# A change to a kernel

A Trainium2 kernel in raw Bass. Each change is traced through the code before it is run; then its result is given, and at the end why.

## The inputs

From the reference program:

~~~python
kernel_name = 'mk_gnn_preln_d2_gnn_r32_90ac50'
~~~

The reference program's inputs, by name, type and shape:

~~~text
x: float32 [3125, 128]
src: int32 [50000]
dst: int32 [50000]
L0_gnn_W1: float32 [256, 256]
L0_gnn_b1: float32 [256]
L0_gnn_W2: float32 [512, 128]
L0_gnn_b2: float32 [128]
L1_gnn_W_l0: float32 [256, 128]
L1_gnn_b_l0: float32 [256]
L1_gnn_W_r0: float32 [256, 128]
L1_gnn_W_l1: float32 [256, 256]
L1_gnn_b_l1: float32 [256]
L1_gnn_W_r1: float32 [256, 256]
L1_gnn_W_lin1: float32 [256, 256]
L1_gnn_b_lin1: float32 [256]
L1_gnn_W_lin2: float32 [128, 256]
L1_gnn_b_lin2: float32 [128]
~~~

## The kernel

This version passes the check below. Parts that the changes do not touch are left out, as marked.

~~~python
from contextlib import ExitStack
import concourse.bass as bass
from concourse import mybir
F32 = mybir.dt.float32
F16 = mybir.dt.float16
I32 = mybir.dt.int32
ALU = mybir.AluOpType
ACT = mybir.ActivationFunctionType
AX = mybir.AxisListType.X
ds = bass.ds
N = 3125
E = 50000
D = 128
H = 256
P = 125
S = N // P
ER = 125
EC = E // ER
WD = 5
NWIN = N // WD
KEY = 128
WKEY = WD * S * KEY
CAP = 128
GW = 4
QG = NWIN // P
DIV_M, DIV_S = 4195, 19
C = 500
NFULL = N // C
NCH = NFULL + 1
BANK = 512
NW = 14
HALVES = {True: ((0, 2), (2, 4)), False: ((0, 1),)}
LN_SCALE = 4096.0
# ... lines 34 to 39 stand in the diff
def width(full):
    return C if full else N - NFULL * C
def sage_program(nc, x, src, dst, W1, b1, W2, b2, Wl0, bl0, Wr0, Wl1, bl1, Wr1, Wa, ba, Wb, bb, out):
    ctx = ExitStack()
    with ctx:
        def sb(name, cols, dt=F32):
            return ctx.enter_context(nc.sbuf_tensor(name, [128, cols], dt))
        sems = {}
        def sem(name):
            if name not in sems:
                sems[name] = ctx.enter_context(nc.semaphore(name))
            return sems[name]
        def over(t, at, cols, dt):
            n = cols * (2 if dt == F16 else 4) // 2
            v = t[:, at // 2:at // 2 + n]
            return v if dt == F16 else v.bitcast(dt)
        key_d = nc.dram_tensor("key_d", [E + ER * 2], F32, kind="Internal").ap()
# ... lines 57 to 60 left out
        hs_d1 = nc.dram_tensor("hs_d1", [N, 2 * D], F16, kind="Internal").ap()
        hs_d2 = nc.dram_tensor("hs_d2", [N, 2 * D], F16, kind="Internal").ap()
        hs_d3 = nc.dram_tensor("hs_d3", [N, 2 * D], F16, kind="Internal").ap()
        hs_d4 = nc.dram_tensor("hs_d4", [N, 2 * H], F16, kind="Internal").ap()
        adj = sb("adj", S * N + 1, F16)
        hs_a = sb("hs_a", S * 2 * D, F16)
        hs_b = sb("hs_b", S * 2 * H, F16)
        wts = sb("wts", 1024)
        invc = sb("invc", C)
        aggT = sb("aggT", 2 * C)
        actT = sb("actT", 2 * C)
        zT = sb("zT", C)
        identf = sb("identf", 128)
        identh = sb("identh", 128, F16)
        st = sb("st", 24)
        iota = sb("iota", P * GW, F16)
        col = sb("col", 40)
        ps = ctx.enter_context(nc.psum_tensor("ps", [128, 8 * BANK], F32))
        def bank(i, cols=BANK, rows=128):
            return ps[0:rows, i * BANK:i * BANK + cols]
        b1c, b2c, bl0c, bl1c, bac, bbc = (col[:, 0:2], col[:, 2:3], col[:, 3:5], col[:, 5:7], col[:, 7:9], col[:, 9:10])
        s3, is3, b3s = col[:, 10:12], col[:, 12:14], col[:, 14:16]
# ... lines 83 to 89 stand in the diff
        bndz = col[:, 26:27]
        mhalf = col[:, 28:32]
        o = [0]
        def lay(cols, dt):
            at = o[0]
            o[0] += (cols * (2 if dt == F16 else 4) + 63) // 64 * 64
            return over(adj, at, cols, dt)
# ... lines 97 to 117 stand in the diff
        iota5 = lay(C, F16)[0:ER]
        zeros = lay(C, F16)[0:ER]
        onesh = lay(128, F16)[0:ER]
        oh = lay(C, F16)[0:ER]
# ... lines 122 to 127 stand in the diff
        by_window = lambda t: t.rearrange("p (v w) -> p v w", w=GW)
        ohp = [by_window(over(hs_b, up + 2560 + 1024 * i, P * GW, F16)) for i in range(4)]
        ohn = [by_window(over(hs_b, up + 6656 + 1024 * i, P * GW, F16)) for i in range(4)]
        iota4 = by_window(iota)
        selfT = over(hs_b, up + 10752, C, F32)
        xin, yc, sqb, x1b = (over(hs_b, up + 2048 * i, 4 * D, F32)[0:P] for i in range(4))
        selfc = over(hs_b, up + 8192, C, F32)
        bns = over(hs_b, up + 10240, 4 * 6, F32)[0:P]
        mv = over(hs_b, up + 10368, 4 * 2, F32)[0:P]
        w4 = over(hs_a, 0, 1792, F32)
        x1in = over(hs_a, 7168, 4 * D, F32)[0:P]
        outb = over(hs_a, 9216, 4 * D, F32)[0:P]
        w1v = wts[:, 0:512].rearrange("p (k o) -> p k o", k=2)
        w2v = wts[:, 512:1024].rearrange("p (k o) -> p k o", k=4)
        ha = hs_a[0:P]
# ... lines 143 to 150 stand in the diff
            return v[:, :, part, :]
        class Link:
            def __init__(self, eng, name, base=0):
                self.eng, self.sem, self.base, self.n = eng, sem(name), base, 0
            def __call__(self, ins):
                self.n += 1
                ins.then_inc(self.sem, 1)
                self.eng.wait_ge(self.sem, self.base + self.n)
        def wait_past(eng, name, value):
            if not isinstance(value, int) or value > 0:
                eng.wait_ge(sem(name), value)
        def chunks(eng, emit):
            emit(0, True)
# ... lines 164 to 195 stand in the diff
            lk(last)
            if in_loop:
                lk.eng.sem_inc(sem(p + "stats_seen"), 1)
            for t in range(T):
                last = nc.vector.bn_aggr(mean_var[:, 2 * t:2 * t + 2], stats[:, 6 * t:6 * t + 6])
            lk(last)
            mv2 = tiles(mean_var[:, 0:2 * T], 2)
            nc.vector.tensor_scalar(out_v, mv2[:, :, 1], 1e-5, LN_SCALE ** -2, ALU.add, ALU.mult).then_inc(sem(p + "var"), 1)
            nc.vector.tensor_tensor(tiles(XC[:, 0:T * D], D), tiles(X[:, 0:T * D], D),
                                    mv2[:, :, 0:1].to_broadcast([P, T, D]), ALU.subtract).then_inc(sem(p + "centred"), 1)
        block = ctx.enter_context(nc.Block())
        h0v = ha.rearrange("p (t k d) -> p t k d", k=2, d=D)
        WN = {"l0": (0, 1, 2), "r0": (256, 1, 2), "l1": (512, 2, 2), "r1": (1024, 2, 2), "a": (1536, 2, 2), "b": (2048, 2, 1)}
        def sp_layers(sp, slow):
            if not slow:
                sp.wait_ge(sem("inverse"), 1)
                with nc.allow_non_contiguous_dma(reason="runs of 5 inverse degrees"):
                    sp.dma_start(inv_d.rearrange("(g q j) -> q g j", q=P, j=WD),
                                 deg.rearrange("q (g j) -> q g j", j=WD)).then_inc(sem("inv_out"), 16)
            else:
                def store_inv(c, full):
                    sp.wait_ge(sem("sd_inv"), c + 1)
                    sp.dma_start(inv_d[ds(c * C, width(full))].rearrange("(o e) -> o e", o=1),
                                 invc[0:1, 0:width(full)]).then_inc(sem("inv_out"), 16)
                    sp.wait_ge(sem("inv_out"), 16 * c + 16)
                    sp.sem_inc(sem("inv_out_seen"), 1)
                chunks(sp, store_inv)
            ninv = NCH if slow else 1
            sp.wait_ge(sem("inv_out"), 16 * ninv)
# ... lines 225 to 237 left out
            sp.wait_ge(sem("n_low"), 1)
# ... lines 239 to 249 left out
            sp.dma_start(wts[:, 0:512], wt_d[:, 0:512]).then_inc(sem("w0_in"), 16)
# ... lines 251 to 255 left out
            def load_x(c, full):
                sp.dma_start(tiles(xin[:, 0:width(full) // P * D], D),
                             x[ds(c * C, width(full)), :].rearrange("(t p) d -> p t d", p=P)).then_inc(sem("p2_x"), 16)
# ... lines 259 to 261 left out
            def step2(c, full, nxt):
# ... lines 263 to 270 left out
                sp.dma_start(x1_d[ds(c * C, width(full)), :].rearrange("(t p) d -> p t d", p=P),
                             tiles(x1b[:, 0:width(full) // P * D], D)).then_inc(sem("p2_x1_out"), 16)
# ... lines 273 to 294 left out
            def step4(c, full, nxt):
# ... lines 296 to 299 left out
                sp.dma_start(out[ds(c * C, width(full)), :].rearrange("(t p) d -> p t d", p=P),
                             tiles(outb[:, 0:width(full) // P * D], D)).then_inc(sem("p4_out"), 16)
# ... lines 302 to 305 left out
        def branch(eng, layers):
            eng.wait_ge(sem("flag"), 1)
# ... lines 308 to 312 left out
        def pool_layers(pool, slow):
# ... lines 314 to 318 left out
            def gathers(ph, hd, w, c):
                with pool.Fori(0, EC) as j:
                    u = c * EC + j
                    pool.wait_ge(sem(f"p{ph}_edge"), 2 * u + 2)
                    pool.sem_inc(sem(f"p{ph}_edge_seen"), 1)
                    pool.indirect_dma_start(gbuf[:, 0:2 * w], None, hd,
                                            bass.IndirectOffsetOnAxis(idx, 0)).then_inc(sem(f"p{ph}_gathered"), 16)
# ... lines 326 to 336 left out
            def rstd2(c, full):
                nt = width(full) // P
                pool.wait_ge(sem("p2_var"), c + 1)
                nc.gpsimd.tensor_tensor(st[0:P, 16:16 + nt], st[0:P, 12:12 + nt], mhalf[0:P, 0:nt], ALU.pow).then_inc(sem("p2_rstd"), 1)
# ... lines 341 to 344 left out
        def dve_slow(dve, ph, c):
            with dve.Fori(0, EC) as j:
# ... lines 347 to 349 left out
                nc.vector.tensor_scalar(oh, iota5, dstrel[:, ds(j, 1)], None, ALU.is_equal).then_inc(sem(f"p{ph}_edge"), 1)
            dve.wait_ge(sem(f"p{ph}_edge"), 2 * EC * (c + 1))
            Link(dve, f"dve_slow{ph}", c)(nc.vector.tensor_scalar(dstrel, dstrel, float(-C), None, ALU.add))
        def pe_slow(pe, ph, c, full, accs, w):
# ... lines 354 to 356 left out
            with pe.Fori(0, EC) as j:
                u = c * EC + j
# ... lines 359 to 369 left out
        def dve_layers(dve, slow):
            if slow:
                dve.wait_ge(sem("slow_consts"), 3)
                dve.sem_inc(sem("p0_edge_used"), 1)
                Link(dve, "dve_s0")(nc.vector.tensor_copy(dstrel, dstf))
                def degrees(c, full):
                    n = width(full)
                    lk = Link(dve, "dve_s1", c)
                    dve_slow(dve, 0, c)
                    dve.wait_ge(sem("p0_agg"), c + 1)
                    wait_past(dve, "inv_out", 16 * c)
                    lk(nc.vector.tensor_scalar(invc[:, 0:n], bank(2, n), 1.0, None, ALU.max))
                    nc.vector.reciprocal(invc[:, 0:n], invc[:, 0:n]).then_inc(sem("sd_inv"), 1)
                chunks(dve, degrees)
            def slow_reset(ph):
                if slow:
                    dve.sem_inc(sem(f"p{ph}_edge_used"), 1)
                    Link(dve, f"dve_s{ph + 1}")(nc.vector.tensor_copy(dstrel, dstf))
            def group(g, slot, full, wait):
# ... lines 389 to 391 left out
                for oh, key in ((ohp[slot], kp), (ohn[slot], kn)):
                    last = nc.vector.tensor_tensor(oh[:, :, 0:nw], iota4[:, :, 0:nw],
                                                   key[:, ds(win, nw)].unsqueeze(1).to_broadcast([128, P, nw]), ALU.is_equal)
# ... lines 395 to 398 left out
                    group(c * S + i, i - 1, full, c * S + i - 3)
            def build_rest(c, full):
                group(c * S + 3, 2, full, c * S)
                with dve.Fori(0, (S - 4) // 3) as h:
# ... lines 403 to 408 stand in the diff
                dve.wait_ge(sem("p1_agg"), c + 1)
                wait_past(dve, "p1_h1", 2 * c)
                nc.vector.tensor_tensor(aggT[:, 0:n], bank(2, n), invc[:, 0:n], ALU.mult).then_inc(sem("p1_agg_out"), 1)
            def self_out(c, full):
# ... lines 413 to 415 left out
                nc.vector.tensor_scalar(selfT[:, 0:n], bank(7, n), b2c, None, ALU.add).then_inc(sem("p1_self"), 1)
            def low(c, full):
                nt = width(full) // P
                dve.wait_ge(sem("p1_high"), c + 1)
                nc.vector.tensor_tensor(hs_write(hbz, c, full, 1, D), tiles(bank(3, nt * D, P), D),
                                        hs_write(hbz, c, full, 0, D), ALU.subtract).then_inc(sem("p1_low"), 1)
            def slow1(c, full):
# ... lines 423 to 425 left out
                low(c, full)
            def step1(c, full, nxt, first=False, second=False):
                if nxt is not None:
                    build_first(c + 1, nxt)
                if not first:
                    agg_out(c - 1, True)
                    if not second:
                        low(c - 2, True)
# ... lines 434 to 436 left out
                    self_out(c - 1, True)
            slow_reset(1)
            if slow:
                chunks(dve, slow1)
# ... lines 441 to 446 stand in the diff
                    step1(c, True, True)
                step1(NFULL - 1, True, False)
                step1(NFULL, False, None)
                agg_out(NFULL, False)
                low(NFULL - 1, True)
                self_out(NFULL, False)
                low(NFULL, False)
            slow_reset(2)
            dve.wait_ge(sem("p1_self_out"), 16 * NCH)
            def step2(c, full):
                n = width(full)
                nt = n // P
                lk = Link(dve, "dve2", 3 * c)
                if slow:
                    dve_slow(dve, 2, c)
                o2 = aggT[:, 0:n]
# ... lines 463 to 465 left out
                nc.vector.scalar_tensor_tensor(o2, ps[:, ds(c * BANK, n)], izs, invc[:, 0:n], ALU.mult, ALU.mult).then_inc(sem("p2_agg_out"), 1)
                dve.wait_ge(sem("p2_agg_out"), c + 1)
                dve.wait_ge(sem("p2_self"), 16 * c + 16)
                nc.vector.tensor_tensor(o2, o2, selfc[:, 0:n], ALU.add).then_inc(sem("p2_sum"), 1)
                bc = lambda a: a.unsqueeze(2).to_broadcast([P, nt, D])
                v = lambda t: tiles(t[:, 0:nt * D], D)
                m, sm, ls = st[0:P, 0:nt], st[0:P, 4:4 + nt], st[0:P, 8:8 + nt]
                y = tiles(bank(7, nt * D, P), D)
                dve.wait_ge(sem("p2_turned"), c + 1)
                lk(nc.vector.tensor_reduce(m, y, AX, ALU.max))
                nc.vector.tensor_tensor(v(yc), y, bc(m), ALU.subtract).then_inc(sem("p2_shifted"), 1)
# ... lines 477 to 479 left out
                nc.vector.tensor_tensor(v(x1b), v(xin), v(yc), ALU.add).then_inc(sem("p2_x_used"), 1)
                dve.wait_ge(sem("p2_exp"), c + 1)
                nc.vector.tensor_reduce(sm, v(sqb), AX, ALU.add).then_inc(sem("p2_expsum"), 1)
                dve.wait_ge(sem("p2_lse"), c + 1)
                dve.wait_ge(sem("p2_x_used"), c + 1)
                nc.vector.tensor_tensor(v(x1b), v(x1b), bc(ls), ALU.subtract).then_inc(sem("p2_x1"), 1)
                dve.wait_ge(sem("p2_x1"), c + 1)
                dve.sem_inc(sem("p2_x1_seen"), 1)
                ln_stats(lk, x1b, yc, nt, bns, mv, st[0:P, 12:12 + nt], "p2_", in_loop=True)
                dve.wait_ge(sem("p2_high"), c + 1)
                nc.vector.tensor_tensor(hs_write(ha, c, full, 1, D), v(sqb), hs_write(ha, c, full, 0, D),
                                        ALU.subtract).then_inc(sem("p2_low"), 1)
# ... lines 492 to 494 left out
            def step3(c, full):
# ... lines 496 to 502 left out
                nc.vector.tensor_tensor(aggT[:, 0:n], bank(2, n), invc[:, 0:n], ALU.mult).then_inc(sem("p3_agg_out"), 1)
                for k, (t0, t1) in enumerate(HALVES[full]):
                    dve.wait_ge(sem("p3_high"), 2 * c + k + 1)
                    nc.vector.tensor_tensor(hs_write(hbz, c, full, 1, H)[:, t0:t1], tiles(bank(6 + k, (t1 - t0) * H, P), H),
                                            hs_write(hbz, c, full, 0, H)[:, t0:t1], ALU.subtract).then_inc(sem("p3_low"), 1)
            chunks(dve, step3)
            slow_reset(4)
            def step4(c, full):
# ... lines 511 to 516 left out
                for h in range(2):
                    dve.wait_ge(sem("p4_agg"), 2 * c + h + 1)
                    nc.vector.tensor_tensor(aggT[:, h * C:h * C + n], bank(h, n), invc[:, 0:n], ALU.mult).then_inc(sem("p4_agg_out"), 1)
# ... lines 520 to 522 left out
                nc.vector.tensor_tensor(outb[:, 0:nt * D], bank(3, nt * D, P), x1in[:, 0:nt * D], ALU.add).then_inc(sem("p4_sum"), 1)
            chunks(dve, step4)
        def act_layers(act, slow):
            def build(c, full, a, b):
                nd = C // S if full else WD
                def group(g, k):
                    act.wait_ge(sem("counted"), g + 1)
                    at = g * (C // S) if full else NFULL * C + (g - NFULL * S) * WD
                    v = adj[0:P, 0:S * N].rearrange("p (t n) -> p t n", n=N)
                    nc.scalar.activation(v[:, :, ds(at, nd)], bank(k, nd * S, P).rearrange("p (d t) -> p t d", t=S),
                                         ACT.Copy).then_inc(sem("evicted"), 1)
# ... lines 534 to 538 left out
            def h0_turned(c, full):
# ... lines 540 to 542 left out
                nc.scalar.activation(aggT[:, C:C + n], bank(6, n), ACT.Copy).then_inc(sem("p1_h0T"), 1)
            def relu(c, full):
                n = width(full)
                wait_past(act, "p1_selfs", c)
                for m in range(2):
                    act.wait_ge(sem("p1_h1"), 2 * c + m + 1)
                    nc.scalar.activation(actT[:, m * C:m * C + n], bank(4 + m, n), ACT.Relu, bias=b1c[:, m:m + 1]).then_inc(sem("p1_relu"), 1)
            def z_out(c, full):
# ... lines 551 to 553 left out
                nc.scalar.activation(zT[:, 0:n], bank(6, n), ACT.Identity, scale=zs).then_inc(sem("p1_zT"), 1)
            def high(c, full):
                nt = width(full) // P
                act.wait_ge(sem("p1_turned"), c + 1)
                nc.scalar.activation(hs_write(hbz, c, full, 0, D), tiles(bank(3, nt * D, P), D), ACT.Copy).then_inc(sem("p1_high"), 1)
            def whole(c, full):
                for part in (h0_turned, relu, z_out, high):
                    part(c, full)
            def step1(c, full, nxt, first=False, second=False):
                if not first:
                    h0_turned(c - 1, True)
                    if not second:
                        high(c - 2, True)
                for part, a, b in ((relu, 0, CUT1), (z_out, CUT1, CUT2), (None, CUT2, S - 1)):
                    if nxt is not None:
                        build(c + 1, nxt, a, b)
                    if part and not first:
                        part(c - 1, True)
# ... lines 572 to 580 stand in the diff
                step1(1, True, True, second=True)
                with act.Fori(2, NFULL - 1) as c:
                    step1(c, True, True)
                step1(NFULL - 1, True, False)
                step1(NFULL, False, None)
                high(NFULL - 1, True)
                whole(NFULL, False)
            def step2(c, full):
# ... lines 589 to 596 left out
                for t in range(nt):
                    last = nc.scalar.activation(sqb[:, t * D:(t + 1) * D], yc[:, t * D:(t + 1) * D], ACT.Relu,
                                                scale=st[0:P, 16 + t:17 + t])
                last.then_inc(sem("p2_relu"), 1)
                act.wait_ge(sem("p2_relu"), c + 1)
                nc.scalar.activation(hs_write(ha, c, full, 0, D), tiles(v(sqb), D), ACT.Copy).then_inc(sem("p2_high"), 1)
            chunks(act, step2)
            act.wait_ge(sem("p2_x1_out"), 16 * NCH)
            def step3(c, full):
# ... lines 606 to 609 left out
                nc.scalar.activation(aggT[:, C:C + n], bank(3, n), ACT.Copy).then_inc(sem("p3_ownT"), 1)
                wait_past(act, "p3_turned", 2 * c)
                for m in range(2):
                    act.wait_ge(sem("p3_h3"), 2 * c + m + 1)
                    nc.scalar.activation(actT[:, m * C:m * C + n], bank(4 + m, n), ACT.Relu, bias=b3s[:, m:m + 1],
                                         scale=s3[:, m:m + 1]).then_inc(sem("p3_relu"), 1)
                for k, (t0, t1) in enumerate(HALVES[full]):
                    act.wait_ge(sem("p3_turned"), 2 * c + k + 1)
                    nc.scalar.activation(hs_write(hbz, c, full, 0, H)[:, t0:t1], tiles(bank(6 + k, (t1 - t0) * H, P), H),
                                         ACT.Copy).then_inc(sem("p3_high"), 1)
            chunks(act, step3)
            h3T = wts[:, 0:2 * C]
            def step4(c, full):
                n = width(full)
                for m in range(2):
# ... lines 625 to 627 left out
                    nc.scalar.activation(h3T[:, m * C:m * C + n], bank(2 + m, n), ACT.Copy).then_inc(sem("p4_ownT"), 1)
                for m in range(2):
                    act.wait_ge(sem("p4_h4"), 2 * c + m + 1)
                    nc.scalar.activation(actT[:, m * C:m * C + n], bank(4 + m, n), ACT.Relu, bias=bl1c[:, m:m + 1]).then_inc(sem("p4_relu"), 1)
                for m in range(2):
                    act.wait_ge(sem("p4_lin1"), 2 * c + m + 1)
                    nc.scalar.activation(aggT[:, m * C:m * C + n], bank(6 + m, n), ACT.Relu, bias=bac[:, m:m + 1]).then_inc(sem("p4_relu2"), 1)
                act.wait_ge(sem("p4_lin2"), c + 1)
                nc.scalar.activation(h3T[:, 0:n], bank(2, n), ACT.Identity, bias=bbc).then_inc(sem("p4_lin2T"), 1)
            chunks(act, step4)
        def pe_layers(pe, slow):
# ... lines 639 to 674 left out
            def hidden1(c, full):
# ... lines 676 to 679 left out
                for m in range(2):
                    dense(4 + m, n, [(w1v[:, 0, m * 128:m * 128 + 128], aggT[:, C:C + n]),
                                     (w1v[:, 1, m * 128:m * 128 + 128], aggT[:, 0:n])]).then_inc(sem("p1_h1"), 1)
            def second1(c, full):
                n = width(full)
                pe.wait_ge(sem("p1_relu"), 2 * c + 2)
                dense(6, n, [(w2v[:, 2 + m, :], actT[:, m * C:m * C + n]) for m in range(2)]).then_inc(sem("p1_zm"), 1)
                wait_past(pe, "p1_self", c)
                dense(7, n, [(w2v[:, m, :], actT[:, m * C:m * C + n]) for m in range(2)]).then_inc(sem("p1_selfs"), 1)
# ... lines 689 to 728 left out
            pe.wait_ge(sem("n_low"), 1)
            pe.wait_ge(sem("w1_scaled"), 1)
# ... lines 731 to 796 left out
            def hidden3(c, full):
# ... lines 798 to 801 left out
                for m in range(2):
                    dense(4 + m, n, [(wts[:, 256 + m * 128:384 + m * 128], aggT[:, C:C + n]),
                                     (wts[:, m * 128:m * 128 + 128], aggT[:, 0:n])]).then_inc(sem("p3_h3"), 1)
            def turn3(c, full):
                pe.wait_ge(sem("p3_relu"), 2 * c + 2)
                wait_past(pe, "p3_low", 2 * c)
                for k, (t0, t1) in enumerate(HALVES[full]):
                    for t in range(t0, t1):
                        for m in range(2):
                            at = ((t - t0) * 2 + m) * 128
                            last = nc.tensor.transpose(bank(6 + k, 4 * D, P)[:, at:at + 128],
                                                       actT[:, m * C + t * P:m * C + (t + 1) * P], identf[:])
# ... lines 814 to 820 left out
            h3T = wts[:, 0:2 * C]
            def own4(c, full):
                wait_past(pe, "p4_lin2T", c)
                own(hbz, H, 0, 2, c, full).then_inc(sem("p4_own"), 1)
                wait_past(pe, "p4_sum", c)
                own(hbz, H, 1, 3, c, full).then_inc(sem("p4_own"), 1)
            def hidden4(c, full):
# ... lines 828 to 832 left out
                for m in range(2):
                    o = slice(m * 128, m * 128 + 128)
                    dense(4 + m, n, [(r1v[:, 0, o], h3T[:, 0:n]), (r1v[:, 1, o], h3T[:, C:C + n]),
                                     (l1v[:, 0, o], aggT[:, 0:n]), (l1v[:, 1, o], aggT[:, C:C + n])]).then_inc(sem("p4_h4"), 1)
            def lin1(c, full):
# ... lines 838 to 840 left out
                for m in range(2):
                    o = slice(m * 128, m * 128 + 128)
                    dense(6 + m, n, [(av[:, k, o], actT[:, k * C:k * C + n]) for k in range(2)]).then_inc(sem("p4_lin1"), 1)
            def lin2(c, full):
                n = width(full)
                pe.wait_ge(sem("p4_relu2"), 2 * c + 2)
                dense(2, n, [(bv[:, k, :], aggT[:, k * C:k * C + n]) for k in range(2)]).then_inc(sem("p4_lin2"), 1)
            def turn4(c, full):
                pe.wait_ge(sem("p4_lin2T"), c + 1)
                for t in range(width(full) // P):
                    last = nc.tensor.transpose(bank(3, 4 * D, P)[:, t * D:(t + 1) * D], h3T[:, t * P:(t + 1) * P], identf[:])
                last.then_inc(sem("p4_turned"), 1)
            staged(4, [(fixed(0), hbz, H, 0), (fixed(1), hbz, H, 1)],
# ... lines 854 to 856 left out
                for part in (own4, hidden4, lin1, lin2, turn4):
                    part(NFULL, False)
        @block.sync
# ... lines 860 to 881 stand in the diff
        @block.gpsimd
        def _(pool):
            nc.gpsimd.memset(identf[:], 0.0).then_inc(sem("pool"), 1)
            nc.gpsimd.memset(identh[:], 0.0).then_inc(sem("pool"), 1)
# ... lines 886 to 892 stand in the diff
                nc.gpsimd.affine_select(out=t[:], in_=t[:], compare_op=ALU.not_equal, fill=1.0, base=0,
                                        pattern=[[-1, 128]], channel_multiplier=1).then_inc(sem("ident"), 1)
            nc.gpsimd.iota(thr, [[WD * P, QG]], base=0, channel_multiplier=WD,
                           allow_small_or_imprecise_dtypes=True).then_inc(sem("iota"), 1)
            nc.gpsimd.iota(iota4, [[1, P], [0, GW]], base=0, channel_multiplier=0,
                           allow_small_or_imprecise_dtypes=True).then_inc(sem("iota"), 1)
            pool.wait_ge(sem("rowi"), 1)
            pool.wait_ge(sem("key_out"), 32)
# ... lines 901 to 912 stand in the diff
            lk = Link(dve, "dve")
            dve.wait_ge(sem("dst_in"), 16)
            nc.vector.tensor_copy(dstf, dst_i).then_inc(sem("dstf"), 1)
            dve.wait_ge(sem("src_in"), 16)
            lk(nc.vector.tensor_scalar(t_i, src_i, float(DIV_M), None, ALU.mult))
            lk(nc.vector.tensor_scalar(s_i, t_i, DIV_S, None, ALU.logical_shift_right))
            dve.wait_ge(sem("dstf"), 1)
            lk(nc.vector.scalar_tensor_tensor(keyf, dstf, float(S * KEY), src_i, ALU.mult, ALU.add))
            nc.vector.scalar_tensor_tensor(keyf, s_i, float(KEY - P), keyf, ALU.mult, ALU.add).then_inc(sem("keys"), 1)
            dve.wait_ge(sem("ident"), 2)
            nc.vector.tensor_scalar(diag, identf[0:ER, 0:ER], dstf[:, 0:1], None, ALU.mult).then_inc(sem("diag"), 1)
# ... lines 924 to 976 stand in the diff
                lk(nc.vector.tensor_scalar(bound, bound, TOP, None, ALU.mult))
# ... lines 978 to 1026 stand in the diff
                at, kt, mt = WN[name]
                for k in range(kt):
# ... lines 1029 to 1050 stand in the diff
def kernel(**inputs):
    import numpy as _np
    import concourse.bacc as _bacc
    from concourse import mybir as _mybir
# ... lines 1055 to 1065 left out
~~~

## The check

Each version is built for the chip and then run in the instruction-level simulator with its race detector on. The run must end, and the outputs must be finite and agree with the reference within bounds. A version can fail by a data race, a semaphore race, a deadlock, NaN or inf, wrong values, a read of memory that it has not written, or a refusal by the build. The simulator fills memory that was never written with NaN and refuses most reads of bytes that still belong to an earlier tile.

## Change 1, to the kernel above

~~~diff
--- before.py
+++ after.py
@@ -34,6 +34,7 @@
 LN_BOUND = 11.5
 TOP = 32768.0
 SLOT0 = 3
+XA = 10
 CUT1, CUT2 = 6, 12
 EXP_MASK = 0x7F800000
 EXP_FLIP = 254 << 23
@@ -83,7 +84,8 @@
         zs, izs = col[:, 16:17], col[:, 17:18]
         bnd = col[:, 18:20]
         tmp2 = col[:, 20:22]
-        epsc = col[:, 22:23]
+        bl0a = col[:, 32:34]
+        b1a = col[:, 34:36]
         ones_c = col[:, 23:24]
         flag_f = col[:, 24:25]
         flag_i = col[:, 25:26].bitcast(I32)
@@ -97,21 +99,21 @@
         dst_i, src_i, t_i, s_i = (lay(EC, I32)[0:ER] for _ in range(4))
         dstf, keyf, dstrel = (lay(EC, F32)[0:ER] for _ in range(3))
         rows = lay(QG * EC, F32)[0:P]
-        gk = lay(QG * CAP, F32)[0:P]
-        scr = lay(2 * H * QG, F32)
-        xs0, xc0, sq0 = (lay(S * D, F32)[0:P] for _ in range(3))
+        junk = [lay(128, F32)[0:P] for _ in range(3 * QG)]
+        absw = lay(768, F32)
         wn = lay(2304, F32)
         wt_s = lay(2304, F32)
         thr = lay(QG, F32)[0:P]
         wbase = lay(QG, F32)[0:P]
-        cnt = lay(8 * QG, F32)[0:P]
+        below = lay(QG, F32)[0:P]
         rowi = lay(QG, I32)[0:P]
         rowf = lay(QG, F32)[0:P]
         starti = lay(QG, I32)[0:P]
         diag = lay(ER, F32)[0:ER]
         onesf = lay(128, F32)
-        deg = lay(QG * WD, F32)[0:P]
-        st0 = lay(S * 4, F32)[0:P]
+        bns0 = lay(S * 6, F32)[0:P]
+        mv0 = lay(S * 2, F32)[0:P]
+        var0, nmean0, rstd0, nmr0, mhalf0 = (lay(S, F32)[0:P] for _ in range(5))
         k_i = lay(NWIN, I32)
         kp_i = lay(NWIN, I32)
         padk = lay(256, F32)
@@ -122,6 +124,11 @@
         gbuf = lay(2 * H, F16)[0:ER]
         idx = lay(1, I32)[0:ER]
         assert o[0] <= S * N * 2
+        gk = aggT[0:P, 0:QG * CAP]
+        cnt = aggT[0:P, QG * CAP:QG * CAP + QG * (WD + 1)].rearrange("p (g j) -> p g j", j=WD + 1)
+        deg = aggT[0:P, QG * (CAP + WD + 1):QG * (CAP + WD + 1) + QG * WD]
+        junk4 = [aggT[0:P, QG * (CAP + 2 * WD + 1) + 32 + i * CAP:QG * (CAP + 2 * WD + 1) + 32 + (i + 1) * CAP] for i in range(2)]
+        xs0 = over(hs_b, 0, S * D, F32)[0:P]
         up = S * 2 * D * 2
         kp = over(hs_b, up, NWIN, F16)
         kn = over(hs_b, up + 1280, NWIN, F16)
@@ -143,8 +150,6 @@
         hbz = hs_b[0:P]
         def tiles(t, w):
             return t.rearrange("p (t d) -> p t d", d=w)
-        def absolute(o, v):
-            return nc.vector.tensor_scalar(o.bitcast(I32), v.bitcast(I32), 0x7FFFFFFF, None, ALU.bitwise_and)
         def hs_write(h, c, full, part, w):
             n = width(full) // P
             v = h[:, ds(c * (4 * 2 * w), n * 2 * w)].rearrange("p (t k d) -> p t k d", k=2, d=w)
@@ -164,32 +169,6 @@
             with eng.Fori(1, NFULL) as c:
                 emit(c, True)
             emit(NFULL, False)
-        def ln_dve(dve, lk, p, k, X, XC, SQ, stat, T, hi, lo, before=None):
-            m, v = stat[:, 0:T], stat[:, T:2 * T]
-            bc = lambda a: a.unsqueeze(2).to_broadcast([P, T, D])
-            X3, XC3, SQ3 = (tiles(t, D) for t in (X, XC, SQ))
-            lk(nc.vector.tensor_reduce(m, X3, AX, ALU.add))
-            lk(nc.vector.tensor_scalar(m, m, 1.0 / D, None, ALU.mult))
-            nc.vector.tensor_tensor(XC3, X3, bc(m), ALU.subtract).then_inc(sem(p + "centred"), 1)
-            if before:
-                before()
-            dve.wait_ge(sem(p + "squares"), k)
-            nc.vector.tensor_reduce(v, SQ3, AX, ALU.add).then_inc(sem(p + "sumsq"), 1)
-            dve.wait_ge(sem(p + "std"), k)
-            lk(nc.vector.reciprocal(v, v))
-            lk(nc.vector.tensor_scalar(v, v, LN_SCALE, None, ALU.mult))
-            dve.wait_ge(sem(p + "centred"), k)
-            nc.vector.tensor_tensor(SQ3, XC3, bc(v), ALU.mult).then_inc(sem(p + "normed"), 1)
-            dve.wait_ge(sem(p + "high"), k)
-            nc.vector.scalar_tensor_tensor(lo, SQ3, 0.0, hi, ALU.max, ALU.subtract).then_inc(sem(p + "low"), 1)
-        def ln_act(act, p, k, XC, SQ, stat, T, hi):
-            v = stat[:, T:2 * T]
-            act.wait_ge(sem(p + "centred"), k)
-            nc.scalar.activation(SQ, XC, ACT.Square).then_inc(sem(p + "squares"), 1)
-            act.wait_ge(sem(p + "sumsq"), k)
-            nc.scalar.activation(v, v, ACT.Sqrt, bias=epsc[0:P], scale=1.0 / D).then_inc(sem(p + "std"), 1)
-            act.wait_ge(sem(p + "normed"), k)
-            nc.scalar.activation(hi, tiles(SQ, D), ACT.Relu).then_inc(sem(p + "high"), 1)
         def ln_stats(lk, X, XC, T, stats, mean_var, out_v, p, in_loop=False):
             for t in range(T):
                 last = nc.vector.bn_stats(stats[:, 6 * t:6 * t + 6], X[:, t * D:(t + 1) * D])
@@ -403,6 +382,17 @@
                     for k in range(3):
                         g = c * S + 3 * h + 4 + k
                         group(g, k, full, g - 2)
+            def degrees_of_windows():
+                lk = Link(dve, "dve_deg")
+                for j in range(1, WD):
+                    for g in range(QG):
+                        last = nc.vector.tensor_scalar(junk4[g % 2], gk[:, g * CAP:(g + 1) * CAP], float(j * S * KEY), None,
+                                                       ALU.is_lt, ALU.add, accum_out=cnt[:, g, j:j + 1])
+                lk(last)
+                lk(nc.vector.tensor_tensor(deg.rearrange("p (g j) -> p g j", j=WD), cnt[:, :, 1:WD + 1], cnt[:, :, 0:WD],
+                                           ALU.subtract))
+                lk(nc.vector.tensor_scalar(deg, deg, 1.0, None, ALU.max))
+                nc.vector.reciprocal(deg, deg).then_inc(sem("inverse"), 1)
             def agg_out(c, full):
                 n = width(full)
                 dve.wait_ge(sem("p1_inv"), 16 * c + 16)
@@ -441,6 +431,7 @@
             else:
                 build_first(0, True)
                 build_rest(0, True)
+                degrees_of_windows()
                 step1(0, True, True, first=True)
                 step1(1, True, True, second=True)
                 with dve.Fori(2, NFULL - 1) as c:
@@ -572,9 +563,7 @@
             if slow:
                 chunks(act, whole)
             else:
-                act.wait_ge(sem("n_low"), 1)
                 act.wait_ge(sem("wt_out"), 16)
-                act.wait_ge(sem("inv_out"), 16)
                 act.wait_ge(sem("onehot"), 1)
                 build(0, True, 0, S - 1)
                 step1(0, True, True, first=True)
@@ -860,22 +849,24 @@
         def _(sp):
             sp.dma_start(dst_i, dst.rearrange("(r e) -> r e", r=ER)).then_inc(sem("dst_in"), 16)
             sp.dma_start(src_i, src.rearrange("(r e) -> r e", r=ER)).then_inc(sem("src_in"), 16)
-            sp.dma_start(tiles(xs0, D), x.rearrange("(t p) d -> p t d", p=P)).then_inc(sem("x_in"), 16)
-            n = 0
+            sp.wait_ge(sem("padk"), 1)
+            sp.dma_start(key_d[E:E + 250].rearrange("(o e) -> o e", o=1), padk[0:1, 0:250]).then_inc(sem("key_out"), 16)
+            def load_x(t0, t1, name):
+                sp.dma_start(tiles(xs0[:, t0 * D:t1 * D], D),
+                             x[t0 * P:t1 * P, :].rearrange("(t p) d -> p t d", p=P)).then_inc(sem(name), 16)
+            load_x(0, XA, "x_in_a")
+            sp.wait_ge(sem("keys"), 1)
+            sp.dma_start(key_d[0:E].rearrange("(r e) -> r e", r=ER), keyf).then_inc(sem("key_out"), 16)
+            load_x(XA, S, "x_in_b")
             for name, w in (("l0", Wl0), ("r0", Wr0), ("l1", Wl1), ("r1", Wr1), ("a", Wa), ("b", Wb)):
                 at, kt, mt = WN[name]
                 sp.dma_start(wn[:, at:at + kt * mt * 128].rearrange("p (m k) -> p m k", m=mt),
                              w.rearrange("(m p) k -> p m k", p=128)).then_inc(sem("w_in"), 16)
-                n += 1
             sp.dma_start(w1v, W1.rearrange("(k p) o -> p k o", p=128)).then_inc(sem("w_in"), 16)
             sp.dma_start(w2v, W2.rearrange("(k p) o -> p k o", p=128)).then_inc(sem("w_in"), 16)
             for dstc, b, k in ((b1c, b1, 2), (bl0c, bl0, 2), (bl1c, bl1, 2), (bac, ba, 2), (b2c, b2, 1), (bbc, bb, 1)):
                 with nc.allow_non_contiguous_dma(reason="one bias per partition"):
                     sp.dma_start(dstc, b.rearrange("(k p) -> p k", k=k)).then_inc(sem("w_in"), 16)
-            sp.wait_ge(sem("keys"), 1)
-            sp.dma_start(key_d[0:E].rearrange("(r e) -> r e", r=ER), keyf).then_inc(sem("key_out"), 16)
-            sp.wait_ge(sem("padk"), 1)
-            sp.dma_start(key_d[E:E + 250].rearrange("(o e) -> o e", o=1), padk[0:1, 0:250]).then_inc(sem("key_out"), 16)
             sp.wait_ge(sem("wt"), 5)
             sp.dma_start(wt_d, wt_s).then_inc(sem("wt_out"), 16)
             branch(sp, sp_layers)
@@ -886,7 +877,7 @@
             nc.gpsimd.memset(padk[:, :], 1.2e7).then_inc(sem("padk"), 1)
             nc.gpsimd.memset(onesf[:, :], 1.0).then_inc(sem("ones"), 1)
             nc.gpsimd.memset(ones_c, 1.0).then_inc(sem("ones"), 1)
-            nc.gpsimd.memset(epsc, 1e-5).then_inc(sem("ones"), 1)
+            nc.gpsimd.memset(mhalf0, -0.5).then_inc(sem("mhalf0"), 1)
             nc.gpsimd.memset(mhalf, -0.5).then_inc(sem("mhalf"), 1)
             pool.wait_ge(sem("pool"), 2)
             for t in (identf, identh):
@@ -901,12 +892,21 @@
             for g in range(QG):
                 pool.indirect_dma_start(rows[:, g * EC:(g + 1) * EC], None,
                                         key_d[0:E].rearrange("(r e) -> r e", e=EC),
-                                        bass.IndirectOffsetOnAxis(rowi[:, g:g + 1], 0)).then_inc(sem(f"rows{g}"), 16)
+                                        bass.IndirectOffsetOnAxis(rowi[:, g:g + 1], 0)).then_inc(sem(f"gathered{g}"), 16)
             pool.wait_ge(sem("starti"), 1)
             for g in range(QG):
                 pool.indirect_dma_start(gk[:, g * CAP:(g + 1) * CAP], None,
                                         key_d.rearrange("(e o) -> e o", o=1),
-                                        bass.IndirectOffsetOnAxis(starti[:, g:g + 1], 0)).then_inc(sem(f"gk{g}"), 16)
+                                        bass.IndirectOffsetOnAxis(starti[:, g:g + 1], 0)).then_inc(sem(f"gathered{g}"), 16)
+            pool.wait_ge(sem("mhalf0"), 1)
+            pool.wait_ge(sem("n_var"), 2)
+            nc.gpsimd.tensor_tensor(rstd0, var0, mhalf0, ALU.pow).then_inc(sem("n_rstd"), 1)
+            pool.wait_ge(sem("n_rstd"), 1)
+            nc.gpsimd.tensor_tensor(nmr0, nmean0, rstd0, ALU.mult).then_inc(sem("n_rstd"), 1)
+            pool.wait_ge(sem("n_relu"), 1)
+            nc.gpsimd.tensor_copy(h0v[:, :, 0, :], tiles(xs0, D)).then_inc(sem("n_high"), 1)
+            pool.wait_ge(sem("n_high"), 1)
+            nc.gpsimd.tensor_tensor(h0v[:, :, 1, :], tiles(xs0, D), h0v[:, :, 0, :], ALU.subtract).then_inc(sem("n_low"), 1)
             branch(pool, pool_layers)
         @block.vector
         def _(dve):
@@ -924,53 +924,31 @@
             dve.wait_ge(sem("iota"), 2)
             dve.wait_ge(sem("firsts"), 1)
             for g in range(QG):
-                last = nc.vector.tensor_scalar(scr[0:P, 0:ER], bank(0, ER, P), thr[:, g:g + 1], None, ALU.is_lt, ALU.add,
+                last = nc.vector.tensor_scalar(junk[g][:, 0:ER], bank(0, ER, P), thr[:, g:g + 1], None, ALU.is_lt, ALU.add,
                                                accum_out=rowf[:, g:g + 1])
-                lk(last)
+            lk(last)
             lk(nc.vector.tensor_scalar(rowf, rowf, -1.0, 0.0, ALU.add, ALU.max))
             nc.vector.tensor_copy(rowi, rowf).then_inc(sem("rowi"), 1)
-            lk(nc.vector.tensor_scalar(wbase, thr, float(S * KEY), None, ALU.mult))
-            dve.wait_ge(sem("x_in"), 16)
-            def starts():
-                for g in range(QG):
-                    dve.wait_ge(sem(f"rows{g}"), 16)
-                    lk(nc.vector.tensor_scalar(scr[0:P, 0:EC], rows[:, g * EC:(g + 1) * EC], wbase[:, g:g + 1], None,
-                                               ALU.is_lt, ALU.add, accum_out=cnt[:, g:g + 1]))
-                lk(nc.vector.scalar_tensor_tensor(rowf, rowf, float(EC), cnt[:, 0:QG], ALU.mult, ALU.add))
-                nc.vector.tensor_copy(starti, rowf).then_inc(sem("starti"), 1)
-            ln_dve(dve, lk, "n_", 1, xs0, xc0, sq0, st0, S, h0v[:, :, 0, :], h0v[:, :, 1, :], before=starts)
+            nc.vector.tensor_scalar(wbase, thr, float(S * KEY), None, ALU.mult).then_inc(sem("wbase"), 1)
+            for t in range(S):
+                if t in (0, XA):
+                    dve.wait_ge(sem("x_in_b" if t else "x_in_a"), 16)
+                last = nc.vector.bn_stats(bns0[:, 6 * t:6 * t + 6], xs0[:, t * D:(t + 1) * D])
+            last.then_inc(sem("n_stats"), 1)
+            dve.wait_ge(sem("wbase"), 1)
             for g in range(QG):
-                dve.wait_ge(sem(f"gk{g}"), 16)
-                v = gk[:, g * CAP:(g + 1) * CAP]
-                nc.vector.tensor_scalar(v, v, wbase[:, g:g + 1], None, ALU.subtract).then_inc(sem("relative"), 1)
-            dve.wait_ge(sem("relative"), QG)
-            c3 = cnt[:, 0:(WD + 1) * QG].rearrange("p (g j) -> p g j", j=WD + 1)
-            for g in range(QG):
-                for j in range(WD + 1):
-                    last = nc.vector.tensor_scalar(scr[0:P, 0:CAP], gk[:, g * CAP:(g + 1) * CAP], float(j * S * KEY), None,
-                                                   ALU.is_lt, ALU.add, accum_out=c3[:, g, j:j + 1])
-                    lk(last)
-            d3 = deg.rearrange("p (g j) -> p g j", j=WD)
-            lk(nc.vector.tensor_tensor(d3, c3[:, :, 1:WD + 1], c3[:, :, 0:WD], ALU.subtract))
-            nc.vector.tensor_reduce(flag_f[0:P], deg, AX, ALU.add).then_inc(sem("held"), 1)
-            lk(nc.vector.tensor_scalar(deg, deg, 1.0, None, ALU.max))
-            nc.vector.reciprocal(deg, deg).then_inc(sem("inverse"), 1)
-            dve.wait_ge(sem("held_sum"), 1)
-            nc.vector.tensor_scalar(flag_i[0:1], bank(1, 1, 1), float(E), None, ALU.is_equal).then_inc(sem("flag"), 1)
-            dve.wait_ge(sem("keysT"), 1)
-            lk(nc.vector.tensor_copy(k_i[:, 0:4 * P], bank(2, 4 * P)))
-            lk(nc.vector.tensor_copy(k_i[:, 4 * P:NWIN], bank(3, P)))
-            lk(nc.vector.tensor_scalar(kp_i, k_i, KEY - 1, None, ALU.bitwise_and))
-            lk(nc.vector.tensor_copy(kp[:, :], kp_i))
-            lk(nc.vector.tensor_scalar(k_i, k_i, 7, None, ALU.arith_shift_right))
-            lk(nc.vector.tensor_scalar(kn[:, :], k_i, 200.0, -1.0, ALU.min, ALU.max))
-            dve.wait_ge(sem("w_in"), 16 * NW)
-            wa = scr[:, 0:512]
-            lk(nc.vector.tensor_reduce(bnd, wn[:, 0:256].rearrange("p (m k) -> p m k", m=2), AX, ALU.add, apply_absolute_value=True))
-            lk(nc.vector.tensor_reduce(tmp2, wn[:, 256:512].rearrange("p (m k) -> p m k", m=2), AX, ALU.add, apply_absolute_value=True))
+                dve.wait_ge(sem(f"gathered{g}"), 16)
+                last = nc.vector.tensor_scalar(rows[:, g * EC:(g + 1) * EC], rows[:, g * EC:(g + 1) * EC], wbase[:, g:g + 1], None,
+                                               ALU.is_lt, ALU.add, accum_out=below[:, g:g + 1])
+            lk(last)
+            lk(nc.vector.scalar_tensor_tensor(rowf, rowf, float(EC), below, ALU.mult, ALU.add))
+            nc.vector.tensor_copy(starti, rowf).then_inc(sem("starti"), 1)
+            dve.wait_ge(sem("absw"), 1)
+            nc.vector.tensor_reduce(bnd, wn[:, 0:256].rearrange("p (m k) -> p m k", m=2), AX, ALU.add, apply_absolute_value=True)
+            lk(nc.vector.tensor_reduce(tmp2, wn[:, 256:512].rearrange("p (m k) -> p m k", m=2), AX, ALU.add,
+                                       apply_absolute_value=True))
             lk(nc.vector.tensor_tensor(bnd, bnd, tmp2, ALU.add))
-            lk(absolute(tmp2, bl0c))
-            lk(nc.vector.scalar_tensor_tensor(bnd, bnd, LN_BOUND, tmp2, ALU.mult, ALU.add))
+            lk(nc.vector.scalar_tensor_tensor(bnd, bnd, LN_BOUND, bl0a, ALU.mult, ALU.add))
             def pow2(scale, inverse, bound):
                 lk(nc.vector.tensor_scalar(bound, bound, 1e-20, None, ALU.max))
                 lk(nc.vector.reciprocal(bound, bound))
@@ -978,49 +956,76 @@
                 lk(nc.vector.tensor_scalar(scale.bitcast(I32), bound.bitcast(I32), EXP_MASK, None, ALU.bitwise_and))
                 lk(nc.vector.tensor_scalar(inverse.bitcast(I32), scale.bitcast(I32), -1.0, float(EXP_FLIP), ALU.mult, ALU.add))
             pow2(s3, is3, bnd)
-            lk(nc.vector.tensor_tensor(b3s, bl0c, s3, ALU.mult))
-            dve.sem_inc(sem("scale3"), 1)
-            lk(absolute(wa, wts[:, 0:512]))
-            absolute(scr[:, 512:768], wts[:, 768:1024]).then_inc(sem("absw"), 1)
-            lk(absolute(tmp2, b1c))
+            nc.vector.tensor_tensor(b3s, bl0c, s3, ALU.mult).then_inc(sem("scale3"), 1)
             dve.wait_ge(sem("bound1"), 1)
-            nc.vector.scalar_tensor_tensor(bnd, bank(0, 2), LN_BOUND, tmp2, ALU.mult, ALU.add).then_inc(sem("bound1s"), 1)
+            nc.vector.scalar_tensor_tensor(bnd, bank(0, 2), LN_BOUND, b1a, ALU.mult, ALU.add).then_inc(sem("bound1s"), 1)
+            dve.wait_ge(sem("n_stats"), 1)
+            for t in range(S):
+                last = nc.vector.bn_aggr(mv0[:, 2 * t:2 * t + 2], bns0[:, 6 * t:6 * t + 6])
+            lk(last)
+            mv2 = tiles(mv0, 2)
+            nc.vector.tensor_scalar(var0, mv2[:, :, 1], 1e-5, LN_SCALE ** -2, ALU.add, ALU.mult).then_inc(sem("n_var"), 1)
+            nc.vector.tensor_scalar(nmean0, mv2[:, :, 0], -1.0, None, ALU.mult).then_inc(sem("n_var"), 1)
             dve.wait_ge(sem("boundz"), 1)
             lk(nc.vector.tensor_copy(bndz, bank(0, 3)[:, 2:3]))
             pow2(zs, izs, bndz)
-            nc.vector.tensor_scalar(wts[:, 0:512], wts[:, 0:512], 1.0 / LN_SCALE, None, ALU.mult).then_inc(sem("w1_scaled"), 1)
+            for g in range(QG):
+                dve.wait_ge(sem(f"gathered{g}"), 32)
+                v = gk[:, g * CAP:(g + 1) * CAP]
+                nc.vector.tensor_scalar(v, v, wbase[:, g:g + 1], None, ALU.subtract).then_inc(sem("relative"), 1)
+            for g in range(QG):
+                dve.wait_ge(sem("relative"), g + 1)
+                for j in (0, WD):
+                    last = nc.vector.tensor_scalar(junk[(1 + j // WD) * QG + g], gk[:, g * CAP:(g + 1) * CAP],
+                                                   float(j * S * KEY), None, ALU.is_lt, ALU.add, accum_out=cnt[:, g, j:j + 1])
+            lk(last)
+            lk(nc.vector.tensor_tensor(below, cnt[:, :, WD], cnt[:, :, 0], ALU.subtract))
+            nc.vector.tensor_reduce(flag_f[0:P], below, AX, ALU.add).then_inc(sem("held"), 1)
+            dve.wait_ge(sem("keysT"), 1)
+            nc.vector.tensor_copy(k_i[:, 0:4 * P], bank(2, 4 * P))
+            lk(nc.vector.tensor_copy(k_i[:, 4 * P:NWIN], bank(3, P)))
+            dve.wait_ge(sem("held_sum"), 1)
+            nc.vector.tensor_scalar(flag_i[0:1], bank(1, 1, 1), float(E), None, ALU.is_equal).then_inc(sem("flag"), 1)
+            lk(nc.vector.tensor_scalar(kp_i, k_i, KEY - 1, None, ALU.bitwise_and))
+            nc.vector.tensor_copy(kp[:, :], kp_i).then_inc(sem("split"), 1)
+            lk(nc.vector.tensor_scalar(k_i, k_i, 7, None, ALU.arith_shift_right))
+            nc.vector.tensor_scalar(kn[:, :], k_i, 200.0, -1.0, ALU.min, ALU.max).then_inc(sem("split"), 1)
+            dve.wait_ge(sem("split"), 2)
             branch(dve, dve_layers)
         @block.scalar
         def _(act):
-            act.wait_ge(sem("ones"), 3)
-            ln_act(act, "n_", 1, xc0, sq0, st0, S, h0v[:, :, 0, :])
-            act.wait_ge(sem("scale3"), 1)
+            act.wait_ge(sem("w_in"), 16 * NW)
+            nc.scalar.activation(absw[:, 0:512], wts[:, 0:512], ACT.Abs)
+            nc.scalar.activation(absw[:, 512:768], wts[:, 768:1024], ACT.Abs)
+            nc.scalar.activation(b1a, b1c, ACT.Abs)
+            nc.scalar.activation(bl0a, bl0c, ACT.Abs).then_inc(sem("absw"), 1)
+            nc.scalar.activation(wts[:, 0:512], wts[:, 0:512], ACT.Copy, scale=1.0 / LN_SCALE).then_inc(sem("w1_scaled"), 1)
             for k in range(5):
                 act.wait_ge(sem("wturned"), k + 1)
+                turned = ps[:, (4 + k % 4) * BANK:(5 + k % 4) * BANK]
                 if k == 0:
-                    nc.scalar.activation(wt_s[:, 0:512], bank(4), ACT.Copy, scale=1.0 / LN_SCALE).then_inc(sem("wt"), 1)
+                    nc.scalar.activation(wt_s[:, 0:512], turned, ACT.Copy, scale=1.0 / LN_SCALE).then_inc(sem("wt"), 1)
+                    act.wait_ge(sem("scale3"), 1)
                 elif k < 3:
                     for kt in range(2):
                         last = nc.scalar.activation(wt_s[:, 512 * k + 256 * kt:512 * k + 256 * kt + 256],
-                                                    bank(4 + k % 2)[:, 256 * kt:256 * kt + 256], ACT.Identity, scale=is3[:, kt:kt + 1])
+                                                    turned[:, 256 * kt:256 * kt + 256], ACT.Identity, scale=is3[:, kt:kt + 1])
                     last.then_inc(sem("wt"), 1)
                 else:
                     n = 512 if k == 3 else 256
-                    nc.scalar.activation(wt_s[:, 512 * k:512 * k + n], bank(4 + k % 2, n), ACT.Copy).then_inc(sem("wt"), 1)
+                    nc.scalar.activation(wt_s[:, 512 * k:512 * k + n], turned[:, 0:n], ACT.Copy).then_inc(sem("wt"), 1)
+            act.wait_ge(sem("n_rstd"), 2)
+            for t in range(S):
+                v = xs0[:, t * D:(t + 1) * D]
+                last = nc.scalar.activation(v, v, ACT.Relu, bias=nmr0[:, t:t + 1], scale=rstd0[:, t:t + 1])
+            last.then_inc(sem("n_relu"), 1)
             branch(act, act_layers)
         @block.tensor
         def _(pe):
-            pe.wait_ge(sem("ones"), 3)
+            pe.wait_ge(sem("ones"), 2)
             pe.wait_ge(sem("ident"), 2)
             pe.wait_ge(sem("diag"), 1)
             nc.tensor.matmul(bank(0, ER, P), onesf[0:ER, 0:P], diag, start=True, stop=True).then_inc(sem("firsts"), 1)
-            pe.wait_ge(sem("relative"), QG)
-            for g in range(QG):
-                at = 2 * BANK + g * P if g < 4 else 3 * BANK
-                last = nc.tensor.transpose(ps[:, at:at + P], gk[:, g * CAP:(g + 1) * CAP], identf[0:P, 0:P])
-            last.then_inc(sem("keysT"), 1)
-            pe.wait_ge(sem("held"), 1)
-            nc.tensor.matmul(bank(1, 1, 1), flag_f[0:P], onesf[0:P, 0:1], start=True, stop=True).then_inc(sem("held_sum"), 1)
             pe.wait_ge(sem("w_in"), 16 * NW)
             blocks = []
             for name in ("l0", "r0", "l1", "r1", "a", "b"):
@@ -1029,22 +1034,30 @@
                     for m in range(mt):
                         blocks.append(wn[:, at + (m * kt + k) * 128:at + (m * kt + k) * 128 + 128])
             for n, b in enumerate(blocks):
-                if n % 4 == 0 and n >= 8:
-                    pe.wait_ge(sem("wt"), n // 4 - 1)
-                last = nc.tensor.transpose(bank(4 + (n // 4) % 2)[:, (n % 4) * 128:(n % 4) * 128 + 128], b, identf[:])
+                if n == 16:
+                    pe.wait_ge(sem("wt"), 1)
+                last = nc.tensor.transpose(bank(4 + (n // 4) % 4)[:, (n % 4) * 128:(n % 4) * 128 + 128], b, identf[:])
                 if n % 4 == 3 or n == len(blocks) - 1:
                     last.then_inc(sem("wturned"), 1)
             pe.wait_ge(sem("absw"), 1)
+            pe.wait_ge(sem("rowi"), 1)
             for m in range(2):
                 for k in range(2):
-                    last = nc.tensor.matmul(bank(0)[:, m:m + 1], scr[:, k * 256 + m * 128:k * 256 + m * 128 + 128], ones_c,
+                    last = nc.tensor.matmul(bank(0)[:, m:m + 1], absw[:, k * 256 + m * 128:k * 256 + m * 128 + 128], ones_c,
                                             start=(k == 0), stop=(k == 1))
             last.then_inc(sem("bound1"), 1)
             pe.wait_ge(sem("bound1s"), 1)
             for m in range(2):
-                last = nc.tensor.matmul(bank(0)[:, 2:3], scr[:, 512 + m * 128:640 + m * 128], bnd[:, m:m + 1],
+                last = nc.tensor.matmul(bank(0)[:, 2:3], absw[:, 512 + m * 128:640 + m * 128], bnd[:, m:m + 1],
                                         start=(m == 0), stop=(m == 1))
             last.then_inc(sem("boundz"), 1)
+            for g in range(QG):
+                pe.wait_ge(sem("relative"), g + 1)
+                at = 2 * BANK + g * P if g < 4 else 3 * BANK
+                last = nc.tensor.transpose(ps[:, at:at + P], gk[:, g * CAP:(g + 1) * CAP], identf[0:P, 0:P])
+            last.then_inc(sem("keysT"), 1)
+            pe.wait_ge(sem("held"), 1)
+            nc.tensor.matmul(bank(1, 1, 1), flag_f[0:P], onesf[0:P, 0:1], start=True, stop=True).then_inc(sem("held_sum"), 1)
             branch(pe, pe_layers)
 _INS = ["x", "src", "dst", "L0_gnn_W1", "L0_gnn_b1", "L0_gnn_W2", "L0_gnn_b2", "L1_gnn_W_l0", "L1_gnn_b_l0", "L1_gnn_W_r0",
         "L1_gnn_W_l1", "L1_gnn_b_l1", "L1_gnn_W_r1", "L1_gnn_W_lin1", "L1_gnn_b_lin1", "L1_gnn_W_lin2", "L1_gnn_b_lin2"]
~~~

### Trace

**Step 1. Hunks in order.**
- `XA = 10`.
- `epsc` goes; `bl0a`, `b1a` take `col[:, 32:36]`.
- The `adj` overlay drops `gk`, `scr`, `xs0`, `xc0`, `sq0`, `cnt`, `deg`, `st0`; it gains 15 `junk` tiles, `absw`, `below`, `bns0`, `mv0` and five statistics tiles.
- `gk`, `cnt`, `deg`, `junk4` move into `aggT`; `xs0` moves into `hs_b`.
- `absolute`, `ln_dve`, `ln_act` go.
- `degrees_of_windows()` is new on the Vector queue, after `build_rest(0, True)`.
- ACT loses its waits on `n_low` and `inv_out`.
- SP reorders loads; semaphores `x_in_a`, `x_in_b`.
- Pool gets `mhalf0`, `gathered{g}`, the power, the high part and the low part.
- Vector, ACT and PE preludes are rewritten; weight transposes use banks 4 to 7.

**Step 2. Layout.** `QG = 625/125 = 5`. In `aggT`: `gk` is columns 0:640, `cnt` 640:670, `deg` 670:695, `junk4` 727:855 and 855:983. The width is 1000, so it fits. `xs0` is 25*128*4 = 12800 bytes, exactly `up`, so `kp` at `up` is untouched. `col` ends at 36 of 40, and `mhalf` at 28:32 is clear of the new names. The `adj` overlay loses far more than it gains.

**Step 3. Input normalisation.** Are the statistics complete before use? `bn_stats` waits on `x_in_a` at t=0 and `x_in_b` at t=10. `bn_aggr` waits on `n_stats`. `var0` is (var+1e-5)/4096², whose power -0.5 is 4096 times the inverse deviation. Pool waits `n_var` 2 and `mhalf0`, then waits `n_rstd` 1 before the product. ACT waits `n_rstd` 2, and Pool waits `n_relu`, then `n_high`. The values agree with the old formula, and each link has its wait.

**Step 4. Gathers.** `gathered{g}` reaches 16 by the row gather. The second gather waits `starti`, which follows all five waits at 16. Value 32 therefore means both landed. No two DMAs of one semaphore are in flight together.

**Step 5. Weights and PSUM.** There are 18 blocks, so `wturned` rises after n=3, 7, 11, 15, 17. Block 16 reuses bank 4 and waits `wt` 1, the eviction of k=0. ACT then waits `scale3`, which Vector gives before it waits for `bound1`, so no cycle forms. Bank 0 is rewritten after `rowi`, when the counts are read. Keys use banks 2 and 3, the sum bank 1, and Vector reads them after `keysT` and `held_sum`. The in-place scaling of `wts[:, 0:512]` follows its reader on the same ACT queue with no wait between them, and no other reader precedes `w1_scaled`.

**Step 6. Removed `n_low` wait on ACT.** Do overlay tiles still have readers when `build(0, ...)` writes `adj`? `rstd0` and `nmr0` are last read by ACT's Relu, and Pool's product is covered by `n_rstd` 2. `absw`, `below`, `k_i` and `rows` are consumed before `flag` or `split`, and `onehot` comes later on the Vector queue. `wt_s` keeps `wt_out`. Pool's later work reads `hs_b` and writes `hs_a`; PE still prints `pe.wait_ge(sem("n_low"), 1)`.

**Step 7. Removed `inv_out` wait on ACT.** The old `deg` lay in `adj`, so this wait protected SP's read of it. The new `deg` is `aggT` columns 670:695. Who writes those next? `h0_turned(0, True)` does: `nc.scalar.activation(aggT[:, C:C + n], bank(6, n), ACT.Copy)`, columns 500:1000, on all 128 partitions.

**Step 8. First trips on ACT.** `build(0)` runs; `step1(0, first=True)` builds chunk 1 only. `step1(1, second=True)` begins with `h0_turned(0, True)`. ACT has passed `counted` for chunk 1's groups, which need Vector's one-hots for them. Those are issued after `degrees_of_windows()`, so its reads of `gk`, its writes of `cnt` and `junk4`, and the reciprocal into `deg` are behind ACT's write.

**Step 9. The DMA reader.** SP does `sp.wait_ge(sem("inverse"), 1)` and then `sp.dma_start(inv_d..., deg...)`, incrementing `inv_out`. That DMA finishes on its own engines. Does anything carry `inv_out` to ACT before `h0_turned(0)`? The printed waits on it are SP's own, and the slow path's `wait_past(dve, "inv_out", 16 * c)`. Vector takes `p1_inv` only in `agg_out(0)`, which is in Vector's `step1(1)`, after `build_first(2)`. ACT needs nothing of chunk 2 before `h0_turned(0)`. Chunk 1's groups were issued in Vector's `step1(0)`, before any `p1_inv` wait.

**Step 10. Could PE carry it?** `h0_turned(0)` needs bank 6, the node's own features turned, whose input is `hs_a`, ready at `n_low`. That product does not use an inverse degree. The PE lines and lines 540-542 are left out, so a hidden wait is not excluded, but no printed line supplies one. The DMA reads runs of five floats, with completion about 2 µs after issue. ACT builds a whole chunk before its write, so values may well survive; the order nonetheless is missing.

**Step 11. `agg_out(0)` on columns 0:500.** It waits `p1_inv`, loaded after SP's `inv_out` wait. That half is closed.

**Step 12. `junk4`.** The loop writes `junk4[g % 2]` for g = 0..4 with one `lk(last)` after all 20 instructions. At g=4 the tile is 0, and the next j starts at g=0 with tile 0 again, so two consecutive Vector instructions write the same columns with no wait. The old counting loop held `lk(last)` in each trip. The Trainium skill's "VectorE: DVE Perf Modes" page says the drain does not make a same-engine read-after-write safe; for two writes it does not say. Nobody reads the junk, so the values cannot suffer, but it is a second unordered pair for a strict detector.

**Step 13. Weighing.** Values, space and progress hold in what is printed. The strongest suspicion is ACT's write of `aggT[:, 500:1000]` against SP's DMA read of `deg` at 670:695, unordered once `act.wait_ge(sem("inv_out"), 16)` is gone. The `junk4` overwrites, which would come earlier, are weaker. Both point to a data race; the doubt is the hidden PE and ACT lines.

Verdict before the run: it fails with a data race (chance of passing: 33 in 100).

### Result

The version failed with a data race.

~~~text
RaceCondition: Single-core race (core 0)
WRITE(aggT) without proper synchronization with prior op WRITE(aggT) which is DVE instruction #165, but this WRITE is only synchronized with DVE instructions through #158.
Prior Instruction I-1072 : DVE TensorScalarPtr out=[dt.float32@aggT_set+727:[[1000, 125], [1, 128]], dt.float32@aggT_set+641:[[1000, 125], [1, 1]]] in=[dt.float32@aggT_set:[[1000, 125], [1, 128]], 3200] op0=AluOpType.is_lt reverse0=False op1=AluOpType.add reverse1=False apply_transpose=False is_tensor_scalar_addr=False is_scalar_tensor_tensor=False is_tensor_tensor_scan=False negate_second_output=False 
Current Instruction I-1074 : DVE TensorScalarPtr out=[dt.float32@aggT_set+727:[[1000, 125], [1, 128]], dt.float32@aggT_set+653:[[1000, 125], [1, 1]]] in=[dt.float32@aggT_set+256:[[1000, 125], [1, 128]], 3200] op0=AluOpType.is_lt reverse0=False op1=AluOpType.add reverse1=False apply_transpose=False is_tensor_scalar_addr=False is_scalar_tensor_tensor=False is_tensor_tensor_scan=False negate_second_output=False 
~~~

## Trying a fix

Step 12 found it: #165 (`I-1072`, g=0, count at 641) and `I-1074` (g=2, count at 653) both write `junk4[0]` at 727; waits reach #158. Room allows two tiles, so each trip needs its Link. Step 9's `deg` read needs `inv_out` before ACT's `step1(1)`.

~~~diff
--- before.py
+++ after.py
@@ -389,5 +389,5 @@
                         last = nc.vector.tensor_scalar(junk4[g % 2], gk[:, g * CAP:(g + 1) * CAP], float(j * S * KEY), None,
                                                        ALU.is_lt, ALU.add, accum_out=cnt[:, g, j:j + 1])
-                lk(last)
+                        lk(last)
                 lk(nc.vector.tensor_tensor(deg.rearrange("p (g j) -> p g j", j=WD), cnt[:, :, 1:WD + 1], cnt[:, :, 0:WD],
                                            ALU.subtract))
@@ -568,4 +568,5 @@
                 build(0, True, 0, S - 1)
                 step1(0, True, True, first=True)
+                act.wait_ge(sem("inv_out"), 16)
                 step1(1, True, True, second=True)
                 with act.Fori(2, NFULL - 1) as c:
~~~

All 20 counts are now ordered, and `Link` counts its own waits. The ACT wait orders the `deg` DMA before `h0_turned(0, True)` writes columns 500:1000. It comes after ACT's builds of chunks 0 and 1, while `inverse` needs Vector only through chunk 0, so no cycle is visible. No space changes. The remaining risk is a further race hidden behind this one, in reused `aggT`, `hs_b` or `adj`, or in left-out lines. Chance of passing: 80 in 100.

The patched version passed the check.

The pass confirms that a wait in each trip orders the reported pair; the version was not run on a chip. It orders more than needed: within one `j`, neighbouring trips already used different tiles, and only g=4 and the next `j`'s g=0 share one, so alternating two now gains nothing. "So each trip needs its Link" is too strong: a wait before each reuse is enough. No run tested the `inv_out` hunk alone, and its race rests on left-out lines.

## Why change 1 failed

The deciding rule comes from the message: on VectorE, same-queue order does not excuse overlapping writes. Before the change, `lk(last)` in each trip protected the reused `scr`.

On a chip this pair would likely do no harm: nobody reads the junk, the counts land in distinct columns, and the skill pages call VectorE strict FIFO with a DRAIN between ops. This was not run there.

The trace in hindsight. The forecast was right, but led by another suspicion; step 12 holds the real cause. It named tile 0 at g=4 and the next j's g=0, true but later than the first clash, g=0 against g=2 in j=1, which it left out. Step 13 is false in ranking the overwrites as "weaker": they are the reported fault, and the overlap is certain from printed lines. The columns, 20 instructions, 18 blocks and 12800 bytes recount correctly.

Steps 7 to 10, ACT's `aggT[:, C:C + n]` against SP's read of `deg`, partly rest on left-out lines. The patched version waits for `inv_out` before `step1(1, ...)`, so it does not have that fault. No run shows whether the race would have been reported. The result settles step 12's doubt about unread junk.

To carry over. When a per-trip wait is moved behind a loop, check that every output of each trip, discarded elementwise results included, has its own bytes across all trips, or that a wait still stands between one write of those bytes and the next. When a buffer read by a DMA moves, recheck which wait protects it from its new overwriter.
